# A change to a kernel

A Trainium2 kernel in raw Bass. Each change is traced through the code before it is run; then its result is given, and at the end why.

## The inputs

From the reference program:

~~~python
kernel_name = 'mk_gnn_resnorm_d2_gnn_r8_3e3e88'
~~~

The reference program's inputs, by name, type and shape:

~~~text
x: float32 [6250, 256]
src: int32 [200000]
dst: int32 [200000]
edge_attr_64: float32 [200000, 64]
edge_weight: float32 [200000]
L0_gnn_W_edge: float32 [64, 64]
L0_gnn_W_n2m: float32 [128, 256]
L0_gnn_Wq: float32 [128, 128]
L0_gnn_bq: float32 [128]
L0_gnn_Wk: float32 [128, 128]
L0_gnn_bk: float32 [128]
L0_gnn_Wv: float32 [128, 128]
L0_gnn_bv: float32 [128]
L0_gnn_We: float32 [128, 64]
L0_gnn_Wskip: float32 [128, 128]
L0_gnn_bskip: float32 [128]
L0_gnn_Wbeta: float32 [1, 384]
L0_gnn_W_m2n: float32 [256, 128]
L1_gnn_wq: float32 [256, 256]
L1_gnn_bq: float32 [256]
L1_gnn_wk: float32 [256, 256]
L1_gnn_bk: float32 [256]
L1_gnn_wv: float32 [256, 256]
L1_gnn_bv: float32 [256]
L1_gnn_ws: float32 [256, 256]
L1_gnn_bs: float32 [256]
L1_gnn_we: float32 [1, 1]
L1_gnn_be: float32 [1]
L1_gnn_g1: float32 [256]
L1_gnn_b1: float32 [256]
L1_gnn_g2: float32 [256]
L1_gnn_b2: float32 [256]
L1_gnn_w_ff1: float32 [256, 512]
L1_gnn_b_ff1: float32 [512]
L1_gnn_w_ff2: float32 [512, 256]
L1_gnn_b_ff2: float32 [256]
~~~

## The kernel

This version passes the check below. Parts that the changes do not touch are left out, as marked.

~~~python
from contextlib import ExitStack
import numpy as np
import concourse.bass as bass
from concourse import mybir
F32, BF16, I32 = mybir.dt.float32, mybir.dt.bfloat16, mybir.dt.int32
ALU = mybir.AluOpType
ACT = mybir.ActivationFunctionType
ENGINE = mybir.EngineType
AX = mybir.AxisListType
P = 128
N, E, D = 6250, 200000, 256
DM, DR, HEADS = 128, 64, 4
OUTC = DM // HEADS
NW = -(-N // P)
NP = NW * P
JT = 4
SUPER = JT * P
NS = -(-E // SUPER)
EP = NS * SUPER
CH = 8
NI = CH * JT
NC = -(-(NS + NW - 1) // CH)
NPAIR = NC * CH
SG = -(-NS // P)
BIG = 1e30
PLACES = 4
ACCS = 4
OHS = 4
LEAD = 5
SUMMED = (((), (), (0,), (1, 2), (3,), (4, 5), (6,), (7,)),
          ((), (), (0,), (1,), (2, 3), (4,), (5, 6), (7,)))
ONE_HOTS = ((), (), (2, 3), (4,), (5, 6), (7,), (), ())
SLOTS = 2 * CH
NO_NODE = 1 << 20
BY_DVE = 2
U = 4
EPS = 1e-5
def after(eng, sem, value):
    if not (isinstance(value, int) and value <= 0):
        eng.wait_ge(sem, value)
def stand_by(eng, gate, sem, value):
    if isinstance(value, int):
        after(eng, sem, value)
    else:
        eng.wait_ge(sem, value)
        eng.sem_inc(gate, 1)
def build(nc, a, out):
    ctx = ExitStack()
    with ctx:
        def sb(name, shape, dt=F32):
            return ctx.enter_context(nc.sbuf_tensor(name, shape, dt))
        def sem(name):
            return ctx.enter_context(nc.semaphore(name))
        def dram(name, shape, dt=F32):
            return nc.dram_tensor(name, shape, dt, kind="Internal").ap()
# ... lines 56 to 59 left out
        x1_d = dram("x1_d", (NP, D))
# ... lines 61 to 87 left out
        w_f1 = sb("w_f1", [P, 2, 2 * D])
        b_f1 = sb("b_f1", [P, 4])
        w_f2 = sb("w_f2", [P, 4, D])
# ... lines 91 to 110 left out
        ps = ctx.enter_context(nc.psum_tensor("ps", [P, 8, 512], F32))
# ... lines 112 to 119 left out
        rows = sb("rows", [P, SLOTS * JT * (D + 1)])
        space = [rows[:, b * CH * JT * (D + 1):(b + 1) * CH * JT * (D + 1)] for b in range(2)]
        kv_rows = rows[:, 0:SLOTS * JT * D].rearrange("p (s j n) -> p s j n", s=SLOTS, j=JT)
        x1_rows = rows[:, :].rearrange("p (s j n) -> p s j n", s=SLOTS, j=JT)
        HB = SUPER // 2
# ... lines 125 to 166 left out
        used = [0] * len(space)
        def slot_buffers(*shape):
            bufs = []
            for b in range(U):
                size, half = int(np.prod(shape)), b % len(space)
                buf = space[half][:, used[half]:used[half] + size]
                used[half] += size
                bufs.append(buf.rearrange("p (k n) -> p k n", n=shape[1]) if len(shape) == 2 else buf)
            return bufs
        def norm_buffers():
            return [slot_buffers(n) for n in (6, 2, 1, 1)]
        nrow, nacc, nsum, nres = slot_buffers(D), slot_buffers(D + 1), slot_buffers(D + 1), slot_buffers(D + 1)
        nT, nT2, nden = slot_buffers(4, P), slot_buffers(4, P), slot_buffers(HEADS)
        shared = list(used)
        nx, nh, nbig, nxr, nlow, nz = (slot_buffers(2, P), slot_buffers(D), slot_buffers(4 * DM), slot_buffers(DM),
                                       slot_buffers(D + 1), slot_buffers(8))
        norm_x1 = norm_buffers()
        nq = [msg_space[:, b * 512:b * 512 + 512].bitcast(BF16)[:, 0:3 * (D + 1)].rearrange("p (k n) -> p k n", k=3) for b in range(U)]
        used[:] = shared
        nskip, natt, nx2, nup, nffn, nagain, nend = [slot_buffers(D) for _ in range(7)]
        norm_att, norm_ffn, norm_end = norm_buffers(), norm_buffers(), norm_buffers()
# ... lines 188 to 198 left out
        phases = [0]
        def end_phase(eng, n):
            eng.drain().then_inc(s_phase, 1)
            eng.wait_ge(s_phase, 5 * n)
        def held(ap, slot):
            return ap[:, bass.ds(slot, 1), :, :].rearrange("p o j n -> p (o j) n")
        def load_row(engine, ap, low=None, top=None, because=None):
            return nc.values_load_multi_w_load_instructions(ap, engines=[engine], min_val=low, max_val=top,
                                                            skip_runtime_bounds_check_because=because)[1]
        def load_slots(engine, c):
            return zip(range(CH * c, CH * c + CH),
                       load_row(engine, slot_tab[0:1, CH * c:CH * c + CH], 0, SLOTS - 1, "the table holds t & 15"))
        def window(ap, w):
            return ap[bass.ds(w, 1)].rearrange("o p c -> (o p) c")
        def node_rows(ap, w):
            return ap[bass.ds(w * P, P), :]
        def slots(name):
            return [sem(f"{name}{b}") for b in range(U)]
        n0 = dict(load=slots("n0_loaded"), store=slots("n0_stored"), m=sem("n0_m"), mT=sem("n0_mT"),
                  big=sem("n0_projected"), kv=sem("n0_biased"))
        loaded = slots("n_loaded")
        n1 = dict(load=loaded, store=slots("n1_stored"), z=sem("n1_gate_sum"), en=sem("n1_gate_exp"),
                  mix=sem("n1_mixed"), tp=sem("n1_mixedT"), tc=sem("n1_mixedT_copied"), y=sem("n1_out"),
                  x1=sem("n1_x1"), xt=sem("n1_x1T"), xc=sem("n1_x1T_copied"),
                  q=sem("n1_qT"), qc=sem("n1_qT_copied"), qk=sem("n1_qk"), high=sem("n1_high"), low=sem("n1_low"), split=sem("n1_split"))
        def turns(b):
            return -(-(NW - b) // U)
        def loaded2(b, k):
            return 48 * (turns(b) + k)
        n2 = dict(load=loaded, store=slots("n2_stored"), mean=sem("n2_attention"), tp=sem("n2_T"),
                  tc=sem("n2_T_copied"), lin=sem("n2_linear"), x2=sem("n2_x2"),
                  xt=sem("n2_x2T"), xc=sem("n2_x2T_copied"), u=sem("n2_up"), g=sem("n2_gelu"), f=sem("n2_ffn"),
                  skip=sem("n2_skip"), up=sem("n2_x2_bias"), end=sem("n2_x1_bias"), res=sem("n2_result"))
        roots1 = [(sem("n1_var"), sem("n1_rstd")) + tuple(norm_x1)]
        roots2 = [(sem(f"n2_var{r}"), sem(f"n2_rstd{r}")) + tuple(bufs) for r, bufs in enumerate((norm_att, norm_ffn, norm_end))]
        def edge_sems(n):
            names = ("oht", "e", "q", "score", "masked", "turned", "pens", "ends", "arranged", "carries", "spreadback",
                     "landed", "full", "fullT", "below", "prob", "shrink_in", "shrink", "so_in", "so", "msg", "msgp", "agg",
                     "acc", "first", "added")
            s = {x: sem(f"l{n}_{x}") for x in names if n == 0 or x not in ("e", "added")}
            for x in ("gathered", "stored"):
                s[x] = [sem(f"l{n}_{x}{b}") for b in range(2)]
            return s
# ... lines 242 to 250 left out
        L0.s, L0.H, L0.D, L0.table, L0.q_d, L0.acc_d, L0.AW = s_l[0], HEADS, DM, kv_d, q0_d, acc0_d, DM + HEADS
        L1.s, L1.H, L1.D, L1.table, L1.q_d, L1.acc_d, L1.AW = s_l[1], 1, D, x1_d, q1_d, acc1_d, D + 1
# ... lines 253 to 255 left out
        L0.rows, L1.rows = kv_rows, x1_rows
# ... lines 257 to 260 left out
        for L in (L0, L1):
            L.R = NI * L.H
        def chunks(eng, emit):
            emit(0, 0, True, False)
            for c in range(1, NC):
                emit(c, c % 2, True, True)
            emit(NC, NC % 2, False, True)
        def loads_done(L, c, st):
            return L.loads_before + 16 * (CH // PLACES * c + st // PLACES + 1)
        def more(c, st):
            return not (isinstance(c, int) and CH * c + st >= NPAIR)
        def pipeline(eng, *items):
            def step(n):
                for item in items:
                    at = []
                    for stage, lag in item if isinstance(item, list) else [item]:
                        if 0 <= n - lag < NW:
                            k, b = divmod(n - lag, U)
                            at.append(stage(n - lag, b, k))
                    while isinstance(item, list) and at:
                        at = [stage for stage in at if next(stage, "ended") != "ended"]
                        eng.drain()
            lags = [lag for item in items for stage, lag in (item if isinstance(item, list) else [item])]
            for n in range(min(0, *lags), NW + max(lags)):
                step(n)
        def q_ps(L, b):
            if L.H == HEADS:
                return ps[:, 2 * b, :]
            return ps[:, 2 * b:2 * b + 2, :].rearrange("p k n -> p (k n)")
        def e_ps(b):
            return ps[:, 2 * b + 1, :]
        def agg_ps(L, b):
            return ps[:, 4 + b, 0:L.AW]
# ... lines 294 to 297 left out
        def _(sp):
            gate = sem("sp_gate")
            def wait(s, value):
                stand_by(sp, gate, s, value)
# ... lines 302 to 316 left out
            def n0_load(w, b, k):
                wait(n0["m"], w - U + 1)
                sp.dma_start(nx[b][:, :, :], a["xT"][:, :, bass.ds(w * P, P)]).then_inc(n0["load"][b], 16)
            def n0_store_q(w, b, k):
                wait(n0["kv"], w + 1)
                sp.dma_start(window(q0_d, w), nbig[b][:, 0:DM]).then_inc(n0["store"][b], 16)
            pipeline(sp, (n0_load, -3), (n0_store_q, 1))
            for b in range(U):
                sp.wait_ge(n0["store"][b], 48 * turns(b))
            sp.wait_ge(s_zst, 32)
            sp.wait_ge(s_tab, 1)
# ... lines 328 to 330 left out
                def free_idx(c):
                    wait(s["masked"], c - 1)
# ... lines 333 to 341 left out
                def keep_idx(c, par):
                    for st in range(CH):
                        wait(s_idx[st], 16 * (c + 1))
                    sp.dma_start(window(idx_d, c), idx[par][:, :, :].rearrange("p s j -> p (s j)")).then_inc(s_kept, 16)
                def load_idx_chunk(c, par):
                    wait(s_idx[0], L.idx_before + 16 * c)
                    sp.dma_start(idx[par][:, :, :].rearrange("p s j -> p (s j)"), window(idx_d, c)).then_inc(s_idx[0], 16)
# ... lines 349 to 363 left out
                def load_ahead(c, par, st):
                    g = CH * c + st
                    wait(s["q"], g - 1)
                    load_pair(g + 2, (par + (st + 2) // CH) % 2, (st + 2) % CH)
                def tell_landed(g):
                    even, odd = landing.pop(g)
                    sp.wait_ge(s["gathered"][0], even)
                    sp.wait_ge(s["gathered"][1], odd)
                    sp.sem_inc(s["landed"], 1)
# ... lines 373 to 403 left out
            def n1_load(w, b, k):
                wait(n1["x1"], w - U + 1)
                sp.dma_start(nacc[b][:, 0:L0.AW], window(acc0_d, sp.value_load(last_int[0:1, bass.ds(w, 1)]))).then_inc(n1["load"][b], 16)
                sp.dma_start(nxr[b][:, :], window(xr_d, w)).then_inc(n1["load"][b], 16)
                sp.dma_start(nrow[b][:, :], node_rows(a["x"], w)).then_inc(n1["load"][b], 16)
            def n1_store_x1(w, b, k):
                wait(n1["x1"], w + 1)
                sp.dma_start(node_rows(x1_d, w), nres[b][:, 0:D]).then_inc(n1["store"][b], 16)
            def n1_store_q(w, b, k):
                wait(n1["split"], w + 1)
                sp.dma_start(window(q1_d, w).rearrange("p (k n) -> p k n", k=3), nq[b][:, :, :])\
                  .then_inc(n1["store"][b], 16)
            pipeline(sp, (n1_load, -1), (n1_store_x1, 3), (n1_store_q, 4))
            for b in range(U):
                sp.wait_ge(n1["store"][b], 32 * turns(b))
            end_phase(sp, 3)
            edge_loads(L1)
            end_phase(sp, 4)
            def n2_load(w, b, k):
                wait(n2["tp"], w - U + 1)
                wait(n2["skip"], w - U + 1)
                wait(n2["load"][b], loaded2(b, k))
                sp.dma_start(nacc[b][:, :], window(acc1_d, sp.value_load(last_int[0:1, bass.ds(w, 1)]))).then_inc(n2["load"][b], 16)
                sp.dma_start(nrow[b][:, :], node_rows(x1_d, w)).then_inc(n2["load"][b], 16)
            def n2_load_again(w, b, k):
                wait(roots2[2][0], w - U + 1)
                wait(n2["load"][b], loaded2(b, k) + 32)
                sp.dma_start(nagain[b][:, :], node_rows(x1_d, w)).then_inc(n2["load"][b], 16)
            def n2_store(w, b, k):
                wait(n2["res"], w + 1)
                sp.dma_start(node_rows(out, w), nres[b][:, 0:D]).then_inc(n2["store"][b], 16)
            pipeline(sp, (n2_load, -2), (n2_load_again, 1), (n2_store, 6))
            for b in range(U):
                sp.wait_ge(n2["store"][b], 16 * turns(b))
        @block.gpsimd
        def _(pool):
            pool.iota(iota_row[:, :], [[1, P]], base=0, channel_multiplier=0, allow_small_or_imprecise_dtypes=True)
            pool.iota(iota_col[:, :], [[0, 1]], base=0, channel_multiplier=1, allow_small_or_imprecise_dtypes=True)
# ... lines 442 to 481 left out
            def gathers(L):
                s = L.s
                summed = s["msg" if L is L0 else "agg"]
                starts = {}
                for t in range(NS):
                    if t % 8 == LEAD - 1:
                        k = t - LEAD + 1
                        starts.update(zip(range(k, k + 8), load_row(ENGINE.Pool, start_tab[0:1, k:k + 8], 0, NPAIR)))
                    if t >= LEAD:
                        stand_by(pool, gate, s["score"], starts[t - LEAD + 1])
                    if t >= SLOTS:
                        stand_by(pool, gate, summed, starts.pop(t - SLOTS + 1))
                    after(pool, s["gathered"][t % 2], 64 * (t // 2))
                    for j in range(JT):
                        pool.indirect_dma_start(
                            out=L.rows[:, t % SLOTS, j, 0:D], out_offset=None, in_=L.table,
                            in_offset=bass.IndirectOffsetOnAxis(ap=src_all[:, t * JT + j:t * JT + j + 1], axis=0))\
                            .then_inc(s["gathered"][t % 2], 16)
            def root(norm):
                var_ready, rstd_ready, _, _, ve, rstd = norm
                def stage(w, b, k):
                    pool.wait_ge(var_ready, w + 1)
                    pool.tensor_tensor(rstd[b][:, :], ve[b][:, :], minus_half[:, :], ALU.pow).then_inc(rstd_ready, 1)
                return stage
            gathers(L0)
            end_phase(pool, 2)
            def n1_split(w, b, k):
                pool.wait_ge(n1["low"], w + 1)
                pool.tensor_copy(nq[b][:, 1, :], nlow[b][:, :])
                pool.drain()
                pool.tensor_tensor(nq[b][:, 2, :], nlow[b][:, :], nq[b][:, 1, :], ALU.subtract).then_inc(n1["split"], 1)
            pipeline(pool, (root(roots1[0]), 2), (n1_split, 4))
            end_phase(pool, 3)
            pool.memset(x1_rows[:, :, :, D], 1.0)
            pool.drain()
            gathers(L1)
            end_phase(pool, 4)
            def n2_skip(w, b, k):
                pool.wait_ge(n2["load"][b], loaded2(b, k) + 32)
                after(pool, roots2[0][0], w - U + 1)
                pool.tensor_tensor(nskip[b][:, :], nrow[b][:, :], rows1[:, BS, :], ALU.add).then_inc(n2["skip"], 1)
            def n2_x2_bias(w, b, k):
                pool.wait_ge(n2["x2"], w + 1)
                after(pool, roots2[1][0], w - U + 1)
                pool.tensor_tensor(nup[b][:, :], nx2[b][:, :], rows1[:, BF2, :], ALU.add).then_inc(n2["up"], 1)
            def n2_x1_bias(w, b, k):
                pool.wait_ge(n2["load"][b], loaded2(b, k + 1))
                pool.tensor_tensor(nagain[b][:, :], nagain[b][:, :], rows1[:, B2, :], ALU.add).then_inc(n2["end"], 1)
            pipeline(pool, (n2_skip, -1), (n2_x1_bias, 4), (n2_x2_bias, 2), (root(roots2[1]), 4), (root(roots2[0]), 1),
                     (root(roots2[2]), 5))
        @block.scalar
        def _(act):
            gate = sem("act_gate")
            def wait(s, value):
                stand_by(act, gate, s, value)
            act.wait_ge(s_iota, 2)
# ... lines 538 to 540 left out
            def n0_messagesT(w, b, k):
                wait(n0["m"], w + 1)
                wait(n0["big"], w - U + 1)
                act.activation(nT[b][:, 0, :], ps[:, 2 * b, 0:P], ACT.Copy).then_inc(n0["mT"], 1)
            def n0_store_kv(w, b, k):
                wait(n0["kv"], w + 1)
                act.dma_start(node_rows(kv_d, w), nres[b][:, 0:2 * DM]).then_inc(n0["store"][b], 16)
                act.dma_start(window(xr_d, w), nxr[b][:, :]).then_inc(n0["store"][b], 16)
            pipeline(act, (n0_messagesT, 0), (n0_store_kv, 1))
            end_phase(act, 1)
            def edge(L):
                s = L.s
                step_of = {}
                def load_row_of(g):
# ... lines 555 to 558 left out
                    if g % CH == 4:
                        wait(s["first"], g // CH + 1)
                    act.dma_start(dst_row[g % PLACES][:, :], a["dst_row"][bass.ds(step_of.pop(g), 1), :].partition_broadcast(P))\
                       .then_inc(s["ld_row"][g % PLACES], 16)
                def spread_nodes(c, st):
                    c, st = c + st // CH, st % CH
                    g = CH * c + st
                    wait(s["ld_row"][st % PLACES], loads_done(L, c, st))
                    wait(s["q"], g - PLACES + 1)
                    act.activation(L.oht[st % PLACES], dst_row[st % PLACES][:, :], ACT.Abs, scale=-1.0,
                                   bias=node_tab[:, bass.ds(g, 1)])
                def spread_nodes_end(c, st):
                    c, st = c + st // CH, st % CH
                    act.activation(L.oht[st % PLACES], L.oht[st % PLACES], ACT.Relu, scale=-1.0, bias=ones[:, 0:1])\
                       .then_inc(s["oht"], 1)
                    load_row_of(CH * c + st + 2)
                def edge_nodes(c, par, st, first=0):
                    for j in range(first, JT):
                        act.activation(oh[:, st % OHS, j, :], iota_row[:, :], ACT.Abs, scale=-1.0,
                                       bias=rel[par][:, st, j:j + 1])
                def weigh_nodes(par, st):
                    for j in range(BY_DVE, JT):
                        n, o = st * JT + j, oh[:, st % OHS, j, :]
                        i = act.activation(o, o, ACT.Relu, scale=prob_neg[par][:, n:n + 1], bias=prob[par][:, n, 0:1])
                    i.then_inc(s["msgp"], 1)
                def edge_nodes_end(first, count):
                    o = oh[:, first % OHS:first % OHS + count, :, :]
                    act.activation(o, o, ACT.Relu, scale=-1.0, bias=ones[:, 0:1])
                def messages(c, par, st):
                    wait(s["agg"], CH * c + st - OHS + 1)
                    act.activation(msg[st % OHS][:, :, :].rearrange("p j (h c) -> p j h c", h=HEADS)[:, :, :, OUTC],
                                   prob[par][:, st * JT:(st + 1) * JT, :], ACT.Copy).then_inc(s["msgp"], 1)
                def store(c, st):
                    g, b = CH * c + st, st % 2
                    after(act, s["acc"], g + 1)
                    after(act, s["stored"][b], 16 * (CH // 2 * c + st // 2))
                    act.dma_start(window(L.acc_d, g), acc[st % ACCS][:, 0:L.AW]).then_inc(s["stored"][b], 16)
# ... lines 596 to 665 left out
            def n1_gate(w, b, k):
                wait(n1["z"], w + 1)
                act.activation(nz[b][:, 3:4], nz[b][:, 0:1], ACT.Exp, scale=-1.0).then_inc(n1["en"], 1)
            def n1_mixedT(w, b, k):
                wait(n1["tp"], w + 1)
                act.activation(nT[b][:, 0, :], ps[:, 2 * b, 0:P], ACT.Copy).then_inc(n1["tc"], 1)
            def n1_x1T(w, b, k):
                wait(n1["xt"], w + 1)
                act.activation(nT[b][:, 2:4, :], ps[:, 2 * b, 0:2 * P].rearrange("p (k n) -> p k n", k=2), ACT.Copy)\
                   .then_inc(n1["xc"], 1)
            def n1_qT(w, b, k):
                wait(n1["q"], w + 1)
                for m in range(2):
                    i = act.activation(nT2[b][:, m, :], ps[:, 2 * b + 1, m * P:(m + 1) * P], ACT.Identity,
                                       bias=b_q1[:, m:m + 1])
                i.then_inc(n1["qc"], 1)
            def n1_high(w, b, k):
                wait(n1["qk"], w + 1)
                act.activation(nq[b][:, 0, :], ps[:, 2 * b, 0:D + 1], ACT.Copy, scale=D ** -0.5).then_inc(n1["high"], 1)
            pipeline(act, (n1_high, 4), (n1_x1T, 3), (n1_qT, 3), (n1_mixedT, 1), (n1_gate, 0))
            end_phase(act, 3)
            edge(L1)
            end_phase(act, 4)
            def n2_T(w, b, k):
                wait(n2["tp"], w + 1)
                act.activation(nT[b][:, :, :], ps[:, 2 * b, :].rearrange("p (k n) -> p k n", k=4), ACT.Copy)\
                   .then_inc(n2["tc"], 1)
            def n2_x2T(w, b, k):
                wait(n2["xt"], w + 1)
                act.activation(nT[b][:, 0:2, :], ps[:, 2 * b, 0:2 * P].rearrange("p (k n) -> p k n", k=2), ACT.Copy)\
                   .then_inc(n2["xc"], 1)
            def n2_gelu(w, b, k):
                wait(n2["u"], w + 1)
                for m in range(4):
                    i = act.activation(nT2[b][:, m, :], ps[:, 2 * b + 1, m * P:(m + 1) * P], ACT.Gelu_apprx_tanh,
                                       bias=b_f1[:, m:m + 1])
                i.then_inc(n2["g"], 1)
            pipeline(act, (n2_T, 0), (n2_gelu, 3), (n2_x2T, 2))
        @block.vector
        def _(v):
            v.wait_ge(s_iota, 1)
            v.tensor_scalar(ident[:, :], iota_row[:, :], iota_col[:, 0:1], None, ALU.is_equal)
            v.tensor_scalar(tri[:, :], iota_row[:, :], iota_col[:, 0:1], None, ALU.is_gt)
            v.memset(ones[:, :], 1.0)
# ... lines 710 to 782 left out
            def n0_bias(w, b, k):
                v.wait_ge(n0["big"], w + 1)
                after(v, n0["store"][b], 48 * k)
                proj = ps[:, 2 * b + 1, :]
                v.scalar_tensor_tensor(nbig[b][:, 0:DM], proj[:, 0:DM], OUTC ** -0.5, b_qkvs[:, 0:DM], ALU.mult, ALU.add)
                v.tensor_tensor(nres[b][:, 0:2 * DM], proj[:, DM:3 * DM], b_qkvs[:, DM:3 * DM], ALU.add)
                v.tensor_tensor(nxr[b][:, :], proj[:, 3 * DM:4 * DM], b_qkvs[:, 3 * DM:4 * DM], ALU.add)\
                 .then_inc(n0["kv"], 1)
            pipeline(v, (n0_bias, 1))
            end_phase(v, 1)
            def edge(L):
                s, H, R = L.s, L.H, L.R
                slot = {}
                def first_node(c, par):
                    v.wait_ge(s["ld_row"][0], loads_done(L, c, 0))
                    v.tensor_tensor(rel_first[par][0:H, :], dst_row[0][0:H, 0:1], base_tab[0:H, bass.ds(CH * c, 1)],
                                    ALU.subtract).then_inc(s["first"], 1)
                def add_edges(c, par, st):
                    b = st % 2
                    kv = held(kv_rows, slot[CH * c + st]).rearrange("p j (m n) -> p j m n", m=2)
                    v.wait_ge(s["landed"], CH * c + st + 1)
                    v.wait_ge(s["e"], CH * c + st + 1)
                    v.tensor_tensor(kv, kv, e_ps(b).rearrange("p (j n) -> p j n", j=JT).unsqueeze(2)
                                    .to_broadcast([P, JT, 2, DM]), ALU.add).then_inc(s["added"], 1)
                def products(c, par, st):
                    v.wait_ge(s["q"], CH * c + st + 1)
                    half = prod[:, :, st % 2 * DM:(st % 2 + 1) * DM]
                    v.tensor_tensor(half, held(kv_rows, slot[CH * c + st])[:, :, 0:DM],
                                    q_ps(L, st % 2).rearrange("p (j n) -> p j n", j=JT), ALU.mult)
                def scores_of(c, par, st):
                    v.tensor_reduce(score[par][:, st * JT:(st + 1) * JT, :],
                                    prod[:, :, st % 2 * DM:(st % 2 + 1) * DM]
                                    .rearrange("p j (h n) -> p j h n", h=HEADS), AX.X, ALU.add)\
                     .then_inc(s["score"], 1)
# ... lines 817 to 899 left out
                def subtract(c, par):
                    v.tensor_scalar(shrink_in[0:H, :], run_f[par][0:H, 0:1], full[0:H, 0:1], 0.0, ALU.subtract, ALU.min)\
                     .then_inc(s["shrink_in"], 1)
                    v.tensor_scalar(first_oh[0:H, :], iota_row[0:H, :], rel_first[par][0:H, 0:1], None, ALU.is_equal)
                    v.wait_ge(s["fullT"], c + 1)
                    v.tensor_tensor(below[:, 0:R], biased[:, :, 0:H].rearrange("p n h -> p (n h)") if H == HEADS else
                                    biased[:, :, 0], turn_ps[:, 2 * P:2 * P + R], ALU.subtract).then_inc(s["below"], 1)
                def shrink_first(c):
                    v.wait_ge(s["shrink"], c + 1)
                    v.scalar_tensor_tensor(shrink_d[0:H, 0:H], ident[0:H, 0:H], shrink[0:H, 0:1], ident[0:H, 0:H],
                                           ALU.mult, ALU.subtract).then_inc(s["so_in"], 1)
# ... lines 911 to 924 left out
                def shrink_sums(c):
                    v.wait_ge(s["so"], c + 1)
                    v.tensor_scalar(rescale[:, 0:H], so_ps[:, 0:H], 1.0, None, ALU.add)
                    v.drain()
                    v.tensor_tensor(acc_scaled[:, 0:L.AW].rearrange("p (h c) -> p h c", h=H),
                                    acc[(CH - 1) % ACCS][:, 0:L.AW].rearrange("p (h c) -> p h c", h=H),
                                    rescale[:, 0:H].unsqueeze(2).to_broadcast([P, H, L.AW // H]), ALU.mult)
                def accumulate(c, st):
                    g, b = CH * c + st, st % 2
                    old = acc_scaled if st == 0 else acc[(st - 1) % ACCS]
                    v.wait_ge(s["agg"], g + 1)
                    after(v, s["stored"][b], 16 * (CH // 2 * c + st // 2 - ACCS // 2 + 1))
                    v.scalar_tensor_tensor(acc[st % ACCS][:, 0:L.AW], old[:, 0:L.AW], keep_tab[:, bass.ds(g, 1)], agg_ps(L, b),
                                           ALU.mult, ALU.add).then_inc(s["acc"], 1)
# ... lines 939 to 951 left out
                    def sum_and_scan_tiles(c, par):
                        if L is L0 and not (isinstance(c, int) and c == 0):
                            accumulate(c - 1, CH - 1)
                        scan_tiles(c, par)
# ... lines 956 to 1001 left out
            def moments(h, b, norm):
                var_ready, _, stats, mv, ve, _ = norm
                yield
                v.bn_stats(stats[b][:, :], h)
                yield
                v.bn_aggr(mv[b][:, :], stats[b][:, :])
                yield
                v.tensor_scalar(ve[b][:, :], mv[b][:, 1:2], EPS, None, ALU.add).then_inc(var_ready, 1)
            def normal(out_, h, w, b, norm):
                _, rstd_ready, _, mv, _, rstd = norm
                v.wait_ge(rstd_ready, w + 1)
                return v.tensor_scalar(out_, h, mv[b][:, 0:1], rstd[b][:, 0:1], ALU.subtract, ALU.mult)
            def heads(ap):
                return ap.rearrange("p (h c) -> p h c", h=HEADS)
# ... lines 1016 to 1018 left out
            def n1_mean(w, b, k):
                v.wait_ge(n1["load"][b], 48 * (k + 1))
                sums = heads(nacc[b][:, 0:L0.AW])
                def gate_sum(m, part, z):
                    return v.tensor_tensor_reduce(out=mixed[b], in0=part, in1=w_gate[:, m, :], scale=1.0, scalar=z,
                                                  op0=ALU.mult, op1=ALU.add, accum_out=nz[b][:, m:m + 1])
# ... lines 1025 to 1034 left out
            def n1_mix(w, b, k):
                v.wait_ge(n1["en"], w + 1)
                v.tensor_scalar(nz[b][:, 4:5], nz[b][:, 3:4], 1.0, None, ALU.add)
                yield
                v.reciprocal(nz[b][:, 5:6], nz[b][:, 4:5])
                yield
                v.scalar_tensor_tensor(mixed[b], more_x[b], nz[b][:, 5:6], mean[b], ALU.mult, ALU.add)\
                 .then_inc(n1["mix"], 1)
            def n1_residual(w, b, k):
                v.wait_ge(n1["y"], w + 1)
                v.tensor_tensor(nh[b][:, :], nrow[b][:, :], ps[:, 2 * b + 1, 0:D], ALU.add)
                yield from moments(nh[b][:, :], b, roots1[0])
            def n1_norm(w, b, k):
                after(v, n1["store"][b], 32 * k)
                normal(nres[b][:, 0:D], nh[b][:, :], w, b, roots1[0]).then_inc(n1["x1"], 1)
                yield
            def n1_low(w, b, k):
                v.wait_ge(n1["high"], w + 1)
                after(v, n1["split"], w - U + 1)
                v.scalar_tensor_tensor(nlow[b][:, :], ps[:, 2 * b, 0:D + 1], D ** -0.5, nq[b][:, 0, :],
                                       ALU.mult, ALU.subtract).then_inc(n1["low"], 1)
                yield
            pipeline(v, [(n1_norm, 3), (n1_mix, 1), (n1_mean, 0), (n1_residual, 2), (n1_low, 4)])
            end_phase(v, 3)
            edge(L1)
            end_phase(v, 4)
            def n2_weights(w, b, k):
                v.wait_ge(n2["load"][b], loaded2(b, k) + 32)
                v.tensor_scalar(nden[b][:, 0:1], nacc[b][:, D:D + 1], 1e-12, None, ALU.max)
                yield
                v.reciprocal(nden[b][:, 1:2], nden[b][:, 0:1])
            def n2_mean(w, b, k):
                v.tensor_scalar(nsum[b][:, :], nacc[b][:, :], nden[b][:, 1:2], None, ALU.mult).then_inc(n2["mean"], 1)
                yield
                v.wait_ge(n2["skip"], w + 1)
                v.scalar_tensor_tensor(nskip[b][:, :], rows1[:, BV, :], nsum[b][:, D:D + 1], nskip[b][:, :],
                                       ALU.mult, ALU.add)
            def n2_attended(w, b, k):
                v.wait_ge(n2["lin"], w + 1)
                v.tensor_tensor(natt[b][:, :], nskip[b][:, :], ps[:, 2 * b + 1, 0:D], ALU.add)
                yield from moments(natt[b][:, :], b, roots2[0])
            def n2_norm1(w, b, k):
                _, rstd_ready, _, mv, _, rstd = roots2[0]
                v.scalar_tensor_tensor(nx2[b][:, :], natt[b][:, :], mv[b][:, 0:1], rows1[:, G1, :], ALU.subtract, ALU.mult)
                yield
                v.wait_ge(rstd_ready, w + 1)
                v.scalar_tensor_tensor(nx2[b][:, :], nx2[b][:, :], rstd[b][:, 0:1], rows1[:, B1, :], ALU.mult, ALU.add)\
                 .then_inc(n2["x2"], 1)
            def n2_forward(w, b, k):
                v.wait_ge(n2["f"], w + 1)
                v.wait_ge(n2["up"], w + 1)
                v.tensor_tensor(nffn[b][:, :], nup[b][:, :], ps[:, 2 * b, 0:D], ALU.add)
                yield from moments(nffn[b][:, :], b, roots2[1])
            def n2_norm2(w, b, k):
                _, rstd_ready, _, mv, _, rstd = roots2[1]
                v.scalar_tensor_tensor(nffn[b][:, :], nffn[b][:, :], mv[b][:, 0:1], rows1[:, G2, :], ALU.subtract, ALU.mult)
                yield
                v.wait_ge(rstd_ready, w + 1)
                v.wait_ge(n2["end"], w + 1)
                v.scalar_tensor_tensor(nend[b][:, :], nffn[b][:, :], rstd[b][:, 0:1], nagain[b][:, :], ALU.mult, ALU.add)
                yield from moments(nend[b][:, :], b, roots2[2])
            def n2_norm3(w, b, k):
                after(v, n2["store"][b], 16 * k)
                normal(nres[b][:, 0:D], nend[b][:, :], w, b, roots2[2]).then_inc(n2["res"], 1)
                yield
            pipeline(v, [(n2_forward, 4), (n2_mean, 0), (n2_norm1, 2), (n2_norm2, 5), (n2_norm3, 6), (n2_weights, -1), (n2_attended, 1)])
        @block.tensor
        def _(pe):
            gate = sem("pe_gate")
            def mm(out_, lhsT, rhs, first=True, last=True):
                return pe.matmul(out_, lhsT=lhsT, rhs=rhs, start=first, stop=last)
            pe.wait_ge(s_cst, 2)
# ... lines 1107 to 1118 left out
            pe.wait_ge(s_w, 16 * N_WEIGHTS)
            mm(ps[:, 7, 0:DM], w_edge[:, :], w_et[:, :]).then_inc(s_wcp, 1)
            pe.wait_ge(s_begun, 2)
            mm(ps[0:1, 3, 0:P], last_pair[:, 0:1], ident[:, :]).then_inc(s_pairs, 1)
            pe.wait_ge(s_tab, 1)
            pe.wait_ge(s_wc, 1)
            def n0_messages(w, b, k):
                pe.wait_ge(n0["load"][b], 16 * (k + 1))
                after(pe, n0["mT"], w - U + 1)
                for m in range(2):
                    i = mm(ps[:, 2 * b, 0:P], w_n2m[:, m, :], nx[b][:, m, :], m == 0, m == 1)
                i.then_inc(n0["m"], 1)
            def n0_project(w, b, k):
                pe.wait_ge(n0["mT"], w + 1)
                after(pe, n0["kv"], w - U + 1)
                mm(ps[:, 2 * b + 1, :], nT[b][:, 0, :], w_qkvs[:, :]).then_inc(n0["big"], 1)
            pipeline(pe, (n0_messages, 0), (n0_project, 1))
            end_phase(pe, 1)
            def edge(L):
# ... lines 1138 to 1148 left out
                def queries_ready(c, st):
                    pe.wait_ge(s["ld_q"][st % PLACES], loads_done(L, c, st))
                    pe.wait_ge(s["oht"], CH * c + st + 1)
# ... lines 1152 to 1163 left out
                def bias_products(par, st):
                    if L is L1:
                        for j in range(JT):
                            n = st * JT + j
                            i = mm(qb_ps[par][:, 3 * n:3 * (n + 1)], L.oht[st % PLACES][:, j * P:(j + 1) * P],
                                   L.qw[st % PLACES][:, D::D + 1])
                        if st != 1:
                            i.then_inc(s["q"], 1)
                def turn(c):
                    stand_by(pe, gate, s["masked"], c + 1)
                    sc = biased[:, :, 0:H].rearrange("p n h -> p (n h)") if H == HEADS else biased[:, :, 0]
                    pn = pen[:, :, 0:H].rearrange("p n h -> p (n h)") if H == HEADS else pen[:, :, 0]
                    pe.transpose(turn_ps[0:R, 0:P], sc, ident[:, :])
                    pe.transpose(turn_ps[0:R, P:2 * P], pn, ident[:, :]).then_inc(s["turned"], 1)
                def arrange(c):
                    stand_by(pe, gate, s["ends"], c + 1)
                    mm(arr_ps[0:H, :], sel_h[H][0:R, :], spread[0:R, :, :].rearrange("p m n -> p (m n)"))\
                        .then_inc(s["arranged"], 1)
                def carry_back(c):
                    stand_by(pe, gate, s["carries"], c + 1)
                    mm(back_ps[0:R, :], sel_ht[H][0:H, 0:R], carry[0:H, :, :].rearrange("p m n -> p (m n)"))\
                        .then_inc(s["spreadback"], 1)
                def turn_back(c):
                    stand_by(pe, gate, s["full"], c + 1)
                    pe.transpose(turn_ps[:, 2 * P:2 * P + R], full[0:R, :], ident[0:R, 0:R]).then_inc(s["fullT"], 1)
                def shrink_first(c):
                    stand_by(pe, gate, s["so_in"], c + 1)
                    mm(so_ps[:, 0:H], first_oh[0:H, :], shrink_d[0:H, 0:H]).then_inc(s["so"], 1)
                def back(c, par, st):
                    g, b = CH * c + st, st % 2
# ... lines 1194 to 1250 left out
            def n1_mixedT(w, b, k):
                pe.wait_ge(n1["mix"], w + 1)
                pe.transpose(ps[:, 2 * b, 0:P], nbig[b][:, DM:2 * DM], ident[:, :]).then_inc(n1["tp"], 1)
            def n1_out(w, b, k):
                pe.wait_ge(n1["tc"], w + 1)
                mm(ps[:, 2 * b + 1, 0:D], nT[b][:, 0, :], w_m2n[:, :]).then_inc(n1["y"], 1)
            def n1_x1T(w, b, k):
                pe.wait_ge(n1["x1"], w + 1)
                for m in range(2):
                    i = pe.transpose(ps[:, 2 * b, m * P:(m + 1) * P], nres[b][:, m * P:(m + 1) * P], ident[:, :])
                i.then_inc(n1["xt"], 1)
            def n1_qT(w, b, k):
                pe.wait_ge(n1["xc"], w + 1)
                for f in range(2):
                    for m in range(2):
                        i = mm(ps[:, 2 * b + 1, f * P:(f + 1) * P], w_q1[:, m, f * P:(f + 1) * P], nT[b][:, 2 + m, :],
                               m == 0, m == 1)
                i.then_inc(n1["q"], 1)
            def n1_qk(w, b, k):
                pe.wait_ge(n1["qc"], w + 1)
                for m in range(2):
                    i = mm(ps[:, 2 * b, 0:D + 1], nT2[b][:, m, :], w_k1t[:, m, :], m == 0, m == 1)
                i.then_inc(n1["qk"], 1)
# ... lines 1274 to 1276 left out
            end_phase(pe, 4)
            def n2_T(w, b, k):
                pe.wait_ge(n2["mean"], w + 1)
                for m in range(4):
                    part = nsum[b] if m < 2 else nrow[b]
                    i = pe.transpose(ps[:, 2 * b, m * P:(m + 1) * P], part[:, m % 2 * P:(m % 2 + 1) * P], ident[:, :])
                i.then_inc(n2["tp"], 1)
            def n2_lin(w, b, k):
                pe.wait_ge(n2["tc"], w + 1)
                for m in range(4):
                    i = mm(ps[:, 2 * b + 1, 0:D], nT[b][:, m, :], (w_v1 if m < 2 else w_s1)[:, m % 2, :], m == 0, m == 3)
                i.then_inc(n2["lin"], 1)
            def n2_x2T(w, b, k):
                pe.wait_ge(n2["x2"], w + 1)
                for m in range(2):
                    i = pe.transpose(ps[:, 2 * b, m * P:(m + 1) * P], nx2[b][:, m * P:(m + 1) * P], ident[:, :])
                i.then_inc(n2["xt"], 1)
            def n2_up(w, b, k):
                pe.wait_ge(n2["xc"], w + 1)
                for f in range(4):
                    for m in range(2):
                        i = mm(ps[:, 2 * b + 1, f * P:(f + 1) * P], w_f1[:, m, f * P:(f + 1) * P], nT[b][:, m, :],
                               m == 0, m == 1)
                i.then_inc(n2["u"], 1)
            def n2_down(w, b, k):
                pe.wait_ge(n2["g"], w + 1)
                for m in range(4):
                    i = mm(ps[:, 2 * b, 0:D], nT2[b][:, m, :], w_f2[:, m, :], m == 0, m == 3)
                i.then_inc(n2["f"], 1)
            pipeline(pe, (n2_T, 0), (n2_up, 3), (n2_lin, 0), (n2_down, 3), (n2_x2T, 2))
N_WEIGHTS = 17
def kernel(x, src, dst, edge_attr_64, edge_weight, **w):
    import concourse.bacc as bacc
    from concourse.bass_utils import run_bass_kernel_spmd
    def arr(v):
        return np.asarray(v)
    def halves(m):
        m = arr(m)
        return m.reshape(-1, P, m.shape[1]).transpose(1, 0, 2)
    x, src, dst = arr(x), arr(src), arr(dst)
    xp = np.zeros((NP, D), x.dtype)
    xp[:N] = x
    def padded(v, fill):
        p = np.full((EP,) + v.shape[1:], fill, v.dtype)
        p[:E] = v
        return p
    def tiles(v):
        return v.reshape(NS, JT, P).transpose(0, 2, 1)
    dstp = padded(dst, NO_NODE)
    before = np.full(EP, -1, dst.dtype)
    before[1:] = dstp[:-1]
    ew = padded(arr(edge_weight), 0).view(np.int32)
    idx = np.concatenate([tiles(v) for v in (dstp, before, ew)], axis=2)
    sched = np.zeros((SG * P, 3), dst.dtype)
    sched[:, 1] = -P
    sched[:, 2] = -1
    lasts = [min(SUPER * (t + 1), E) - 1 for t in range(NS)]
    sched[:NS, 0] = dst[::SUPER]
    sched[:NS, 1] = dst[lasts]
    sched[1:NS, 2] = dst[lasts[:-1]]
    sched = sched.reshape(SG, P, 3).transpose(1, 0, 2)
    k1t = np.concatenate([arr(w["L1_gnn_wk"]).T, arr(w["L1_gnn_bk"])[:, None]], axis=1)
    arrays = {
        "xT": xp.T.reshape(2, P, NP).transpose(1, 0, 2), "x": xp, "idx": idx, "src": tiles(padded(src, 0)).transpose(1, 0, 2).reshape(P, NS * JT), "dst_row": dstp.reshape(NS, SUPER),
        "ea2": np.concatenate([padded(arr(edge_attr_64), 0).reshape(NS, 2, 2, P, DR).transpose(0, 2, 4, 1, 3).reshape(NS, P, 2 * P),
                               np.zeros((1, P, 2 * P), np.float32)]),
        "sched": sched,
        "w_n2m": halves(arr(w["L0_gnn_W_n2m"]).T),
        "w_qkvs": np.concatenate([arr(w["L0_gnn_" + n]).T for n in ("Wq", "Wk", "Wv", "Wskip")], axis=1),
        "b_qkvs": np.concatenate([arr(w["L0_gnn_" + n]) for n in ("bq", "bk", "bv", "bskip")])[None],
        "w_edge": np.concatenate([arr(w["L0_gnn_W_edge"])] * 2, axis=1), "w_et": arr(w["L0_gnn_We"]).T, "w_beta": arr(w["L0_gnn_Wbeta"]),
        "w_m2n": arr(w["L0_gnn_W_m2n"]).T, "w_q1": halves(w["L1_gnn_wq"]),
        "b_q1": arr(w["L1_gnn_bq"]).reshape(2, P).T, "w_k1t": halves(k1t), "w_v1": halves(w["L1_gnn_wv"]),
        "w_s1": halves(w["L1_gnn_ws"]), "w_f1": halves(w["L1_gnn_w_ff1"]), "b_f1": arr(w["L1_gnn_b_ff1"]).reshape(4, P).T,
        "w_f2": halves(w["L1_gnn_w_ff2"]),
        "rows1": np.concatenate([arr(w["L1_gnn_" + n]) for n in ("bv", "bs", "g1", "b1", "g2", "b2", "b_ff2")])[None],
        "we_be": np.concatenate([arr(w["L1_gnn_we"]).reshape(-1), arr(w["L1_gnn_be"])])[None],
    }
    arrays = {n: np.ascontiguousarray(v) for n, v in arrays.items()}
    nc = bacc.Bacc("TRN2", target_bir_lowering=False, num_devices=1, dynamic_dma_scratch_size=32768)
    aps = {n: nc.dram_tensor("in_" + n, v.shape, mybir.dt.from_np(v.dtype), kind="ExternalInput").ap()
           for n, v in arrays.items()}
    out = nc.dram_tensor("out", (NP, D), F32, kind="ExternalOutput").ap()
    build(nc, aps, out)
    r = run_bass_kernel_spmd(nc, [{"in_" + n: v for n, v in arrays.items()}], core_ids=[0])
    return r.results[0]["out"][:N]
~~~

## The check

Each version is built for the chip and then run in the instruction-level simulator with its race detector on. The run must end, and the outputs must be finite and agree with the reference within bounds. A version can fail by a data race, a semaphore race, a deadlock, NaN or inf, wrong values, a read of memory that it has not written, or a refusal by the build. The simulator fills memory that was never written with NaN and refuses most reads of bytes that still belong to an earlier tile.

## Change 1, to the kernel above

~~~diff
--- before.py
+++ after.py
@@ -176,7 +176,12 @@
         def norm_buffers():
             return [slot_buffers(n) for n in (6, 2, 1, 1)]
         nrow, nacc, nsum, nres = slot_buffers(D), slot_buffers(D + 1), slot_buffers(D + 1), slot_buffers(D + 1)
+        at_T, at_T2 = used[0], used[0] + U // 2 * 4 * P
         nT, nT2, nden = slot_buffers(4, P), slot_buffers(4, P), slot_buffers(HEADS)
+        def of_pair(at, b, m):
+            both = rows[:, :].rearrange("p (h n) -> p h n", h=len(space))
+            first = at + (b // 2 * 4 + m) * P
+            return both[:, :, first:first + P]
         shared = list(used)
         nx, nh, nbig, nxr, nlow, nz = (slot_buffers(2, P), slot_buffers(D), slot_buffers(4 * DM), slot_buffers(DM),
                                        slot_buffers(D + 1), slot_buffers(8))
@@ -224,10 +229,13 @@
         def turns(b):
             return -(-(NW - b) // U)
         def loaded2(b, k):
-            return 48 * (turns(b) + k)
+            return 48 * turns(b) + 32 * (k + 1)
+        def again2(b, k):
+            return 16 * (turns(b) + k + 1)
         n2 = dict(load=loaded, store=slots("n2_stored"), mean=sem("n2_attention"), tp=sem("n2_T"),
                   tc=sem("n2_T_copied"), lin=sem("n2_linear"), x2=sem("n2_x2"),
                   xt=sem("n2_x2T"), xc=sem("n2_x2T_copied"), u=sem("n2_up"), g=sem("n2_gelu"), f=sem("n2_ffn"),
+                  again=n0["load"], read=n1["z"], centre=n1["en"],
                   skip=sem("n2_skip"), up=sem("n2_x2_bias"), end=sem("n2_x1_bias"), res=sem("n2_result"))
         roots1 = [(sem("n1_var"), sem("n1_rstd")) + tuple(norm_x1)]
         roots2 = [(sem(f"n2_var{r}"), sem(f"n2_rstd{r}")) + tuple(bufs) for r, bufs in enumerate((norm_att, norm_ffn, norm_end))]
@@ -269,20 +277,26 @@
             return L.loads_before + 16 * (CH // PLACES * c + st // PLACES + 1)
         def more(c, st):
             return not (isinstance(c, int) and CH * c + st >= NPAIR)
-        def pipeline(eng, *items):
+        def pipeline(eng, *items, group=1):
             def step(n):
                 for item in items:
                     at = []
                     for stage, lag in item if isinstance(item, list) else [item]:
-                        if 0 <= n - lag < NW:
-                            k, b = divmod(n - lag, U)
-                            at.append(stage(n - lag, b, k))
+                        for w in range(group * (n - lag), group * (n - lag + 1)):
+                            if 0 <= w < NW:
+                                k, b = divmod(w, U)
+                                at.append(stage(w, b, k))
                     while isinstance(item, list) and at:
                         at = [stage for stage in at if next(stage, "ended") != "ended"]
                         eng.drain()
             lags = [lag for item in items for stage, lag in (item if isinstance(item, list) else [item])]
-            for n in range(min(0, *lags), NW + max(lags)):
+            for n in range(min(0, *lags), -(-NW // group) + max(lags)):
                 step(n)
+        def ends_pair(w):
+            return w % 2 == 1 or w == NW - 1
+        def up_ps(w, b, f):
+            bank = 4 * (b // 2) + 1 + 2 * (f // 2)
+            return ps[:, bank, f % 2 * D:f % 2 * D + (w % 2 + 1) * P].rearrange("p (h n) -> p h n", n=P)
         def q_ps(L, b):
             if L.H == HEADS:
                 return ps[:, 2 * b, :]
@@ -422,17 +436,15 @@
             def n2_load(w, b, k):
                 wait(n2["tp"], w - U + 1)
                 wait(n2["skip"], w - U + 1)
-                wait(n2["load"][b], loaded2(b, k))
                 sp.dma_start(nacc[b][:, :], window(acc1_d, sp.value_load(last_int[0:1, bass.ds(w, 1)]))).then_inc(n2["load"][b], 16)
                 sp.dma_start(nrow[b][:, :], node_rows(x1_d, w)).then_inc(n2["load"][b], 16)
             def n2_load_again(w, b, k):
                 wait(roots2[2][0], w - U + 1)
-                wait(n2["load"][b], loaded2(b, k) + 32)
-                sp.dma_start(nagain[b][:, :], node_rows(x1_d, w)).then_inc(n2["load"][b], 16)
+                sp.dma_start(nagain[b][:, :], node_rows(x1_d, w)).then_inc(n2["again"][b], 16)
             def n2_store(w, b, k):
                 wait(n2["res"], w + 1)
                 sp.dma_start(node_rows(out, w), nres[b][:, 0:D]).then_inc(n2["store"][b], 16)
-            pipeline(sp, (n2_load, -2), (n2_load_again, 1), (n2_store, 6))
+            pipeline(sp, (n2_load, -2), (n2_load_again, 1), (n2_store, 4), group=2)
             for b in range(U):
                 sp.wait_ge(n2["store"][b], 16 * turns(b))
         @block.gpsimd
@@ -517,7 +529,7 @@
             gathers(L1)
             end_phase(pool, 4)
             def n2_skip(w, b, k):
-                pool.wait_ge(n2["load"][b], loaded2(b, k) + 32)
+                pool.wait_ge(n2["load"][b], loaded2(b, k))
                 after(pool, roots2[0][0], w - U + 1)
                 pool.tensor_tensor(nskip[b][:, :], nrow[b][:, :], rows1[:, BS, :], ALU.add).then_inc(n2["skip"], 1)
             def n2_x2_bias(w, b, k):
@@ -525,10 +537,10 @@
                 after(pool, roots2[1][0], w - U + 1)
                 pool.tensor_tensor(nup[b][:, :], nx2[b][:, :], rows1[:, BF2, :], ALU.add).then_inc(n2["up"], 1)
             def n2_x1_bias(w, b, k):
-                pool.wait_ge(n2["load"][b], loaded2(b, k + 1))
+                pool.wait_ge(n2["again"][b], again2(b, k))
                 pool.tensor_tensor(nagain[b][:, :], nagain[b][:, :], rows1[:, B2, :], ALU.add).then_inc(n2["end"], 1)
-            pipeline(pool, (n2_skip, -1), (n2_x1_bias, 4), (n2_x2_bias, 2), (root(roots2[1]), 4), (root(roots2[0]), 1),
-                     (root(roots2[2]), 5))
+            pipeline(pool, (n2_x2_bias, 1), (root(roots2[1]), 2), (root(roots2[2]), 3), (n2_x1_bias, 2), (root(roots2[0]), 0),
+                     (n2_skip, -2), group=2)
         @block.scalar
         def _(act):
             gate = sem("act_gate")
@@ -695,12 +707,18 @@
                 act.activation(nT[b][:, 0:2, :], ps[:, 2 * b, 0:2 * P].rearrange("p (k n) -> p k n", k=2), ACT.Copy)\
                    .then_inc(n2["xc"], 1)
             def n2_gelu(w, b, k):
-                wait(n2["u"], w + 1)
-                for m in range(4):
-                    i = act.activation(nT2[b][:, m, :], ps[:, 2 * b + 1, m * P:(m + 1) * P], ACT.Gelu_apprx_tanh,
-                                       bias=b_f1[:, m:m + 1])
-                i.then_inc(n2["g"], 1)
-            pipeline(act, (n2_T, 0), (n2_gelu, 3), (n2_x2T, 2))
+                if not ends_pair(w):
+                    return
+                wait(n2["u"], w // 2 + 1)
+                for f in range(4):
+                    act.activation(of_pair(at_T2, b, f)[:, 0:w % 2 + 1, :], up_ps(w, b, f), ACT.Gelu_apprx_tanh,
+                                   bias=b_f1[:, f:f + 1]).then_inc(n2["g"], 1)
+            def n2_norm3(w, b, k):
+                wait(n2["centre"], NW + w + 1)
+                wait(n2["store"][b], 16 * k)
+                act.activation(nres[b][:, 0:D], nend[b][:, :], ACT.Identity, scale=norm_end[3][b][:, 0:1],
+                               bias=nden[b][:, 2:3]).then_inc(n2["res"], 1)
+            pipeline(act, (n2_T, 0), (n2_x2T, 1), (n2_norm3, 4), (n2_gelu, 1), group=2)
         @block.vector
         def _(v):
             v.wait_ge(s_iota, 1)
@@ -1059,7 +1077,7 @@
             edge(L1)
             end_phase(v, 4)
             def n2_weights(w, b, k):
-                v.wait_ge(n2["load"][b], loaded2(b, k) + 32)
+                v.wait_ge(n2["load"][b], loaded2(b, k))
                 v.tensor_scalar(nden[b][:, 0:1], nacc[b][:, D:D + 1], 1e-12, None, ALU.max)
                 yield
                 v.reciprocal(nden[b][:, 1:2], nden[b][:, 0:1])
@@ -1083,7 +1101,7 @@
             def n2_forward(w, b, k):
                 v.wait_ge(n2["f"], w + 1)
                 v.wait_ge(n2["up"], w + 1)
-                v.tensor_tensor(nffn[b][:, :], nup[b][:, :], ps[:, 2 * b, 0:D], ALU.add)
+                v.tensor_tensor(nffn[b][:, :], nup[b][:, :], ps[:, 2 * b + 1, 0:D], ALU.add).then_inc(n2["read"], 1)
                 yield from moments(nffn[b][:, :], b, roots2[1])
             def n2_norm2(w, b, k):
                 _, rstd_ready, _, mv, _, rstd = roots2[1]
@@ -1091,13 +1109,17 @@
                 yield
                 v.wait_ge(rstd_ready, w + 1)
                 v.wait_ge(n2["end"], w + 1)
+                after(v, n2["res"], w - U + 1)
                 v.scalar_tensor_tensor(nend[b][:, :], nffn[b][:, :], rstd[b][:, 0:1], nagain[b][:, :], ALU.mult, ALU.add)
                 yield from moments(nend[b][:, :], b, roots2[2])
-            def n2_norm3(w, b, k):
-                after(v, n2["store"][b], 16 * k)
-                normal(nres[b][:, 0:D], nend[b][:, :], w, b, roots2[2]).then_inc(n2["res"], 1)
-                yield
-            pipeline(v, [(n2_forward, 4), (n2_mean, 0), (n2_norm1, 2), (n2_norm2, 5), (n2_norm3, 6), (n2_weights, -1), (n2_attended, 1)])
+            def n2_centre(w, b, k):
+                _, rstd_ready, _, mv, _, rstd = roots2[2]
+                v.wait_ge(rstd_ready, w + 1)
+                v.scalar_tensor_tensor(nden[b][:, 2:3], mv[b][:, 0:1], -1.0, rstd[b][:, 0:1], ALU.mult, ALU.mult)\
+                 .then_inc(n2["centre"], 1)
+                yield
+            pipeline(v, [(n2_norm1, 1), (n2_centre, 4), (n2_mean, -1)], [(n2_forward, 2), (n2_norm2, 3)],
+                     [(n2_attended, 0), (n2_weights, -2)], group=2)
         @block.tensor
         def _(pe):
             gate = sem("pe_gate")
@@ -1283,6 +1305,8 @@
                 i.then_inc(n2["tp"], 1)
             def n2_lin(w, b, k):
                 pe.wait_ge(n2["tc"], w + 1)
+                if w >= U:
+                    pe.wait_ge(n2["read"], NW + w - U + 1)
                 for m in range(4):
                     i = mm(ps[:, 2 * b + 1, 0:D], nT[b][:, m, :], (w_v1 if m < 2 else w_s1)[:, m % 2, :], m == 0, m == 3)
                 i.then_inc(n2["lin"], 1)
@@ -1292,18 +1316,20 @@
                     i = pe.transpose(ps[:, 2 * b, m * P:(m + 1) * P], nx2[b][:, m * P:(m + 1) * P], ident[:, :])
                 i.then_inc(n2["xt"], 1)
             def n2_up(w, b, k):
+                if not ends_pair(w):
+                    return
                 pe.wait_ge(n2["xc"], w + 1)
                 for f in range(4):
                     for m in range(2):
-                        i = mm(ps[:, 2 * b + 1, f * P:(f + 1) * P], w_f1[:, m, f * P:(f + 1) * P], nT[b][:, m, :],
+                        i = mm(up_ps(w, b, f), w_f1[:, m, f * P:(f + 1) * P], of_pair(at_T, b, m)[:, 0:w % 2 + 1, :],
                                m == 0, m == 1)
                 i.then_inc(n2["u"], 1)
             def n2_down(w, b, k):
-                pe.wait_ge(n2["g"], w + 1)
                 for m in range(4):
-                    i = mm(ps[:, 2 * b, 0:D], nT2[b][:, m, :], w_f2[:, m, :], m == 0, m == 3)
+                    pe.wait_ge(n2["g"], w // 2 * 4 + m + 1) if w % 2 == 0 else None
+                    i = mm(ps[:, 2 * b + 1, 0:D], nT2[b][:, m, :], w_f2[:, m, :], m == 0, m == 3)
                 i.then_inc(n2["f"], 1)
-            pipeline(pe, (n2_T, 0), (n2_up, 3), (n2_lin, 0), (n2_down, 3), (n2_x2T, 2))
+            pipeline(pe, (n2_T, 0), (n2_x2T, 1), (n2_lin, 0), (n2_up, 1), (n2_down, 1), group=2)
 N_WEIGHTS = 17
 def kernel(x, src, dst, edge_attr_64, edge_weight, **w):
     import concourse.bacc as bacc
~~~

### Trace

1. The hunks in order.
- `at_T`, `at_T2`, `of_pair`: a view of `rows` over both halves, covering `nT`/`nT2` of two slots.
- `loaded2` becomes 48·turns + 32(k+1); new `again2`; `again`, `read`, `centre` reuse `n0["load"]`, `n1["z"]`, `n1["en"]`.
- `pipeline` gets `group`; new `ends_pair`; `up_ps` uses banks 1,3 or 5,7.
- SP: two waits on `load` removed, `nagain` load counts on `again`, new lags.
- Pool: new wait values and lags.
- ACT: `n2_gelu` per pair, `g` raised once per f; `n2_norm3` moved here, reading `nend`, `norm_end[3]`, `nden[:, 2:3]`.
- DVE: `n2_forward` reads bank 2b+1 and raises `read`; `n2_norm2` waits `res`; new `n2_centre`; three stage lists.
- PE: `n2_lin` waits `read`; `n2_up` per pair; `n2_down` writes bank 2b+1 with per-m waits on `g`.

2. Does `of_pair` hit the right bytes? After nrow, nacc, nsum, nres each half has used 2·(256+3·257) = 2054 elements. `nT[0]`, `nT[1]` sit at 2054 in halves 0 and 1, `nT[2]`, `nT[3]` at 2566. `first = at + (b//2*4+m)*P` gives 2054+128m and 2566+128m. `at_T2` = 2054+1024 = 3078 is where `nT2[0]` starts. A half of `rows` is 8224 elements, equal to `space[b]`. The views match what `n2_x2T` writes and `n2_down` reads.

3. Are the operands legal? `up_ps` for odd w covers columns 0:256 or 256:512 of one bank, within the 512 limit; rhs is [128, 2, 128]. The `start` of f=1 clears the bank's bits after the f=0 group has ended, and only bits, so f=0's data stays. `n2_norm3` on ACT takes [P,1] scale and bias from SBUF; nend·rstd − mean·rstd equals the old `normal`.

4. Semaphore counts. NW = 49, turns(0) = 13, others 12. The n1 phase leaves `loaded[0]` at 48·13 = 624; w=0 adds 32 → 656 = `loaded2(0,0)`. Last, w=48, k=12: 624+416 = 1040. `n0["load"][0]` ends at 208; `again2(0,0)` = 224. `n1_gate` raises `en` 49 times, so `NW + w + 1` fits. The increment of `n1["z"]` is in lines left out. `u` reaches 25 (24 odd w and w=48); `g` reaches 100 = 48//2·4+3+1.

5. Do the removed waits let two generations of DMA share a count? Load w+4 waits `skip ≥ w+1` (pool passed `loaded2(b,k)`) and `tp ≥ w+1`, which follows `n2_mean`, itself after `n2_weights`' wait. `nagain` load w+4 waits `roots2[2][0] ≥ w+1`, raised after `n2_norm2` waited `end`, raised after the pool's `again2` wait. Both waiters pass before the next increments are issued.

6. A cycle of waits? In pair numbers, at step n:
- DVE list A needs rstd0(n−1), rstd2(n−4), skip(n+1): pool step n−1.
- List B needs f(n−2) from PE step n−1, up, rstd1, end from pool step n−1, res(n−5) from ACT step n−1.
- List C needs lin(n) and load(n+2); SP's load needs T(n) and skip(n).
- PE: T(n) needs mean from DVE step n−1; x2T(n−1) needs list A; lin(n) needs read(n−2) from list B, which precedes C.
- ACT: norm3(n−4) needs centre from list A and store(n−6) from SP step n−2.
- Pool: x1_bias(n−2) needs SP step n−1, which needs norm2(n−4) from DVE step n−1; root0(n) and skip(n+2) need list C's attended(n) and SP step n.
Every edge points to an earlier step or an earlier position, so the run can advance.

7. Even banks and `nT`. T(p) writes bank 2b after `n2_up`(p−2) waited `xc`. x2T(p) comes after lin(p) waited `tc`. ACT overwrites `nT` only after `tp` or `xt`, raised by PE instructions issued after the matmuls that read it; the Trainium skill, "TensorE: Matmul & The Clock Gate", states that matmuls end in program order. Ordered.

8. Odd banks, lin and up. lin(w) waits `read ≥ NW+w−U+1`, DVE's read of bank 2b+1 for w−4. `n2_up` writes both odd banks after `xc ≥ w+1`, which descends from `x2`, which follows `n2_attended` of both nodes. Gelu waits `u`, raised on the last matmul of the pair.

9. Odd banks, `n2_down` against gelu. Pair 0 (w=0,1), step 1. ACT issues at w=1, b=1:
- f=0 reads bank 1, columns 0:256, g→1
- f=1 reads bank 1, columns 256:512, g→2
- f=2 and f=3 read bank 3, g→3, 4.

PE for w=0, b=0: `pe.wait_ge(n2["g"], w // 2 * 4 + m + 1)` with m=0 waits g ≥ 1, then `mm(ps[:, 2 * b + 1, 0:D], ...)` writes bank 1, columns 0:256, all 128 partitions. Is that write ordered against f=1's read of bank 1? PE has seen only g ≥ 1, the completion of f=0. Its other waits in this step (`mean`, `x2`, `tc`, `xc`) all precede `u`, hence precede every gelu. ACT's f=1 waits on nothing after `u`, so it is not held behind the matmul either. The bytes differ, but the Trainium skill, "PSUM — Partial Sum Buffer", states that two engines on one bank and quadrant collide even at disjoint columns, and that the guard must be by bank. The completion of f=0 releases the matmul just as f=1 is next on ACT's queue. A TensorE write and a ScalarE read of bank 1 stand unordered: a PSUM bank conflict.

10. The rest of `n2_down`. m=1 waits g ≥ 2, after which ACT is finished with bank 1. w=1 writes bank 3 without a wait, but follows w=0's m=3 wait of g ≥ 4 on the same queue. Middle trip w=22, b=2: bank 5, wait g ≥ 45, while f=1 (g→46) reads bank 5. Last trip w=48: bank 1, wait 97, f=1 reads columns 256:384. The conflict recurs on all 25 pairs.

11. Moved `n2_norm3`. `nden[b][:, 2:3]` is written by `n2_centre` before `centre` is raised; `nden` has 4 columns, and `n2_weights` touches only 0:2. `nend`, the end rstd and `nden[2:3]` of w+4 are rewritten only after `after(v, n2["res"], w - U + 1)` in `n2_norm2`. `nres` is rewritten after `wait(n2["store"][b], 16 * k)`.

12. Remaining SBUF reuse. `nx2`(p) is rewritten at DVE step p+1, after forward(p−2) at step p waited `up` and `f`. `nsum`(n+1) follows attended(n−1)'s wait on `lin`. `nskip` keeps its wait on `roots2[0][0]`. `nT2`(p) is rewritten after `u`(p), raised by matmuls issued behind down(p−2).

13. Weighing. Counts, views, liveness and SBUF reuse close on printed lines, apart from the unseen count of `n1["z"]`. The one fault is step 9: the first matmul of `n2_down` writes bank 1 with no order against gelu f=1's read of that bank, on every schedule, first at pair 0 of the last phase. The values could still come out right, as the columns are disjoint, but the race detector is expected to report the bank conflict.

Verdict before the run: it fails with a data race (chance of passing: 10 in 100).

### Result

The version failed with a data race.

~~~text
PsumBankConflict: PSUM bank conflict (core 0): PE WRITE(ps) and the earlier Activation READ(ps) both use PSUM bank 1, partitions 0-31, and nothing orders them: the earlier instruction is Activation instruction #8591 and engine PE is only synchronized with Activation instructions through #8590.
Prior Instruction I-78422 : ACT Activation out=[dt.float32@rows_set+3206:[[16448, 128], [8224, 2], [1, 128]]] in=[dt.float32@ps_set+768:[[4096, 128], [1, 256]], dt.float32@b_f1_set+1:[[4, 128], [1, 1]], 1, 0] func=ActivationFunctionType.Gelu_apprx_tanh  update:S[n2_gelu]++1
Current Instruction I-152696 :  PE Matmult wait:S[n2_gelu]>=1 out=[dt.float32@ps_set+512:[[4096, 128], [1, 256]]] in=[dt.float32@w_f2_set:[[1024, 128], [1, 256]], dt.float32@rows_set+3078:[[16448, 128], [1, 128]]] start_tensor_calc=True stop_tensor_calc=False tile_size=(128, 128) tile_position=(0, 0) 
~~~

## Trying a fix

Step 9 found this fault. Activation #8591 reads ps+768 with bias b_f1+1, which is the f=1 call on bank 1. The PE matmul writes ps+512 behind n2_gelu>=1, which only reaches #8590, f=0. A repair can make the first matmul also count f=1.

~~~diff
--- before.py
+++ after.py
@@ -1327,5 +1327,5 @@
             def n2_down(w, b, k):
                 for m in range(4):
-                    pe.wait_ge(n2["g"], w // 2 * 4 + m + 1) if w % 2 == 0 else None
+                    pe.wait_ge(n2["g"], w // 2 * 4 + max(m, 1) + 1) if w % 2 == 0 else None
                     i = mm(ps[:, 2 * b + 1, 0:D], nT2[b][:, m, :], w_f2[:, m, :], m == 0, m == 3)
                 i.then_inc(n2["f"], 1)
~~~

For even w the first matmul now waits until f=0 and f=1 have both left bank 1 or 5. The odd node's bank 3 or 7 stays covered by the even node's m=3 wait, and w=48 waits 98, 98, 99, 100 of 100. ACT needs nothing from `n2_down` to raise these counts, so no cycle arises. The remaining risk is a second fault hidden so far, or the unseen count of `n1["z"]`. Chance of passing: 88 in 100.

The patched version passed the check.

The run confirms that waiting for both f=0 and f=1 before the first `n2_down` matmul closes the reported conflict, and no later fault shows in the simulator; the patched version was not run on a chip. It cures the fault with only the order that the bank needs. It gives up the overlap of that matmul with gelu f=1, and keeps the rest of the change. The try's "ACT needs nothing from `n2_down`" holds only for the same pair: gelu stands on ACT's queue behind `n2_norm3` of earlier pairs, which descends from their `n2_down`. Those matmuls come earlier on PE's queue, so the higher count still closes no cycle.

## Why change 1 failed

The rule, from the Trainium skill, "PSUM — Partial Sum Buffer", is that two engines on one bank and quadrant must be ordered, even when their columns are disjoint. Before the change `n2_down` wrote bank `2 * b` and waited for a `g` raised only after the last gelu of its node. A run on a chip could go wrong too, if the two accesses overlap in time: that page reports a collision error and wrong data.

The trace in hindsight. Step 9 decided it, and step 10 rightly carried it to every pair. Step 13 rests "values could still come out right" on the disjoint columns; on a chip they do not keep the values right once the accesses overlap in time. Step 4 left the count of `n1["z"]` to left-out lines. The patched version keeps the `read` wait and passes, which bears out for the simulator the use made of that count in step 8, and the orderings argued in steps 5 to 8, 11 and 12.

To carry over. When a single wait is split into per-chunk waits and the waiting matmul writes a PSUM bank that the other engine reads in several instructions, check that the first wait value covers the last read of that bank, not only the read of the same columns.
